# A change to a kernel

A Trainium2 kernel in Tile for eight cores. Each change is traced through the code before it is run; then its result is given, and at the end why.

## The reference

~~~python
import numpy as np
import jax
import jax.numpy as jnp
def _softmax(x, axis=-1):
    return jax.nn.softmax(x, axis=axis)
def _gelu(x):
    return jax.nn.gelu(x, approximate=True)
def _silu(x):
    return jax.nn.silu(x)
def _sigmoid(x):
    return jax.nn.sigmoid(x)
def _layernorm(x, axis=-1, eps=1e-05):
    m = jnp.mean(x, axis=axis, keepdims=True)
    v = jnp.var(x, axis=axis, keepdims=True)
    return (x - m) / jnp.sqrt(v + eps)
def _scatter_add(tgt, idx, src, axis=0):
    return tgt.at[idx].add(src)
def _segment_sum(src, seg, n):
    return jax.ops.segment_sum(src, seg, n)
kernel_name = 'mk_flamingo_gated_d1_seqx_r8_244991'
def setup_float32(seed: int=0):
    np.random.seed(seed)
    _w = jnp.asarray
    def _rec_inputs():
        import jax
        import jax.numpy as jnp
        _rk = jax.random.key(0)
        x = 7.22e-05 + 1 * jax.random.normal(jax.random.fold_in(_rk, 1), (2, 512, 128), jnp.float32)
        _lenS = 512 - jax.random.randint(jax.random.fold_in(_rk, 7), (2,), 0, max(1, 512 // 4) + 1, jnp.int32)
        _lenS2 = 154 - jax.random.randint(jax.random.fold_in(_rk, 8), (2,), 0, max(1, 154 // 4) + 1, jnp.int32)
        _ctx_768P = jax.random.normal(jax.random.fold_in(_rk, 11), (2, 16, 96), jnp.float32)
        _ctx_768c = jax.random.dirichlet(jax.random.fold_in(_rk, 511), 0.3 * jnp.ones((16,), jnp.float32), (2, 154))
        _ctx_768t = jnp.einsum('bsk,bkd->bsd', _ctx_768c, _ctx_768P)
        _ctx_768t = _ctx_768t * jax.lax.rsqrt(jnp.mean(jnp.square(_ctx_768t)) + 1e-12) * 0.953939
        ctx_768 = -0.000191848 + 0.999787 * (_ctx_768t + 0.3 * jax.random.normal(jax.random.fold_in(_rk, 611), (2, 154, 96), jnp.float32))
        _g = jax.random.normal(jax.random.fold_in(_rk, 9001), (2, 1), jnp.float32)
        _g = jnp.sign(_g) * jnp.maximum(jnp.abs(_g), 1.0) + (_g == 0) * 1.0
        g_xattn = _g[0]
        g_ffn = _g[1]
        return (x, ctx_768, g_xattn, g_ffn)
    x, ctx_768, g_xattn, g_ffn = _rec_inputs()
    def _L0_xattn_setup():
        import jax, jax.numpy as jnp
        import numpy as np
        NUM_HEADS = 16
        CLAMP = 10000.0
        key = jax.random.key(0)
        ks = jax.random.split(key, 8)
        B, Nq, Nkv, Cq, Ckv = (4, 256, 256, 128, 96)
        s_q = 1.0 / np.sqrt(Cq)
        s_kv = 1.0 / np.sqrt(Ckv)
        return {'query': jax.random.normal(ks[0], (B, Nq, Cq), jnp.float32), 'key_value': jax.random.normal(ks[1], (B, Nkv, Ckv), jnp.float32), 'Wq': jax.random.normal(ks[2], (Cq, Cq), jnp.float32) * s_q, 'bq': jnp.zeros((Cq,), jnp.float32), 'Wk': jax.random.normal(ks[3], (Ckv, Cq), jnp.float32) * s_kv, 'bk': jnp.zeros((Cq,), jnp.float32), 'Wv': jax.random.normal(ks[4], (Ckv, Cq), jnp.float32) * s_kv, 'bv': jnp.zeros((Cq,), jnp.float32), 'Wo': jax.random.normal(ks[5], (Cq, Cq), jnp.float32) * s_q, 'bo': jnp.zeros((Cq,), jnp.float32)}
    _L0_xattn_all = _L0_xattn_setup()
    _L0_xattn_in = {k: v for k, v in _L0_xattn_all.items() if k in ('Wq', 'bq', 'Wk', 'bk', 'Wv', 'bv', 'Wo', 'bo')}
    del _L0_xattn_all
    def _L0_ffn_setup():
        import jax, jax.numpy as jnp
        import numpy as np
        NUM_EXPERTS = 8
        N_EMBD = 128
        D_FF = 4 * N_EMBD
        B, S = (4, 256)
        key = jax.random.key(0)
        ks = jax.random.split(key, 6)
        x = jax.random.normal(ks[0], (B, S, N_EMBD), dtype=jnp.float32)
        gate_w = jax.random.normal(ks[1], (N_EMBD, NUM_EXPERTS), dtype=jnp.float32) * 0.02
        w1 = jax.random.normal(ks[2], (NUM_EXPERTS, N_EMBD, D_FF), dtype=jnp.float32) * 0.02
        b1 = jnp.zeros((NUM_EXPERTS, D_FF), dtype=jnp.float32)
        w2 = jax.random.normal(ks[3], (NUM_EXPERTS, D_FF, N_EMBD), dtype=jnp.float32) * 0.02
        b2 = jnp.zeros((NUM_EXPERTS, N_EMBD), dtype=jnp.float32)
        return {'x': x, 'gate_w': gate_w, 'w1': w1, 'b1': b1, 'w2': w2, 'b2': b2}
    _L0_ffn_all = _L0_ffn_setup()
    _L0_ffn_in = {k: v for k, v in _L0_ffn_all.items() if k in ('gate_w', 'w1', 'b1', 'w2', 'b2')}
    del _L0_ffn_all
    return {'x': x, 'ctx_768': ctx_768, 'g_xattn': g_xattn, 'g_ffn': g_ffn, 'L0_xattn_Wq': _L0_xattn_in['Wq'], 'L0_xattn_bq': _L0_xattn_in['bq'], 'L0_xattn_Wk': _L0_xattn_in['Wk'], 'L0_xattn_bk': _L0_xattn_in['bk'], 'L0_xattn_Wv': _L0_xattn_in['Wv'], 'L0_xattn_bv': _L0_xattn_in['bv'], 'L0_xattn_Wo': _L0_xattn_in['Wo'], 'L0_xattn_bo': _L0_xattn_in['bo'], 'L0_ffn_gate_w': _L0_ffn_in['gate_w'], 'L0_ffn_w1': _L0_ffn_in['w1'], 'L0_ffn_b1': _L0_ffn_in['b1'], 'L0_ffn_w2': _L0_ffn_in['w2'], 'L0_ffn_b2': _L0_ffn_in['b2']}
def reference_float32(x, ctx_768, g_xattn, g_ffn, L0_xattn_Wq, L0_xattn_bq, L0_xattn_Wk, L0_xattn_bk, L0_xattn_Wv, L0_xattn_bv, L0_xattn_Wo, L0_xattn_bo, L0_ffn_gate_w, L0_ffn_w1, L0_ffn_b1, L0_ffn_w2, L0_ffn_b2):
    import jax
    import jax.numpy as jnp
    def _L0_xattn_ref(query, key_value, Wq, bq, Wk, bk, Wv, bv, Wo, bo):
        import jax, jax.numpy as jnp
        import numpy as np
        NUM_HEADS = 16
        CLAMP = 10000.0
        B, Nq, Cq = query.shape
        Nkv = key_value.shape[1]
        H = NUM_HEADS
        D = Cq // H
        scale = D ** (-0.5)
        q = (query @ Wq + bq).reshape(B, Nq, H, D).transpose(0, 2, 1, 3)
        k = (key_value @ Wk + bk).reshape(B, Nkv, H, D).transpose(0, 2, 1, 3)
        v = (key_value @ Wv + bv).reshape(B, Nkv, H, D).transpose(0, 2, 1, 3)
        attn = jnp.einsum('bhqd,bhkd->bhqk', q, k) * scale
        attn = jnp.clip(attn, -CLAMP, CLAMP)
        attn = jax.nn.softmax(attn, axis=-1)
        attn = jnp.where(jnp.any(jnp.isnan(attn)), jnp.asarray(1.0 / Nkv, attn.dtype), attn)
        x = jnp.einsum('bhqk,bhkd->bqhd', attn, v).reshape(B, Nq, Cq)
        return x @ Wo + bo
    def _L0_ffn_ref(x, gate_w, w1, b1, w2, b2):
        import jax, jax.numpy as jnp
        import numpy as np
        NUM_EXPERTS = 8
        N_EMBD = 128
        D_FF = 4 * N_EMBD
        B, S = (4, 256)
        Bb, Ss, D = x.shape
        x_flat = x.reshape(-1, D)
        router_logits = x_flat @ gate_w
        router_probs = jax.nn.softmax(router_logits, axis=-1)
        expert_idx = jnp.argmax(router_probs, axis=-1)
        expert_w = jnp.take_along_axis(router_probs, expert_idx[:, None], axis=1)[:, 0]
        out = jnp.zeros_like(x_flat)
        for e in range(NUM_EXPERTS):
            h = jax.nn.gelu(x_flat @ w1[e] + b1[e], approximate=False)
            y = h @ w2[e] + b2[e]
            sel = expert_idx == e
            out = out + jnp.where(sel, expert_w, 0.0)[:, None] * y
        return out.reshape(Bb, Ss, D)
    x = x + jnp.tanh(g_xattn[0]) * _L0_xattn_ref(_layernorm(x, axis=-1), ctx_768, L0_xattn_Wq, L0_xattn_bq, L0_xattn_Wk, L0_xattn_bk, L0_xattn_Wv, L0_xattn_bv, L0_xattn_Wo, L0_xattn_bo)
    x = x + jnp.tanh(g_ffn[0]) * _L0_ffn_ref(_layernorm(x, axis=-1), L0_ffn_gate_w, L0_ffn_w1, L0_ffn_b1, L0_ffn_w2, L0_ffn_b2)
    return x
_drawn_inputs = setup_float32
def setup_float32(seed=0):
    import zlib
    import numpy as np
    out = dict(_drawn_inputs(seed))
    spreads = {'L0_xattn_bq': (0.0, 0.492),
     'L0_xattn_bk': (0.0, 0.8),
     'L0_xattn_bv': (0.0, 0.1),
     'L0_xattn_bo': (0.0, 0.1),
     'L0_ffn_b1': (0.0, 0.8),
     'L0_ffn_b2': (0.0, 0.52)}
    factors = {'L0_ffn_gate_w': 3.443, 'L0_ffn_w1': 6.788, 'L0_ffn_w2': 6.158}
    for name, (base, spread) in spreads.items():
        noise = np.random.default_rng([zlib.crc32(name.encode()), seed]).standard_normal(out[name].shape)
        drawn = base * np.exp(spread * noise) if base else spread * noise
        out[name] = jnp.asarray(drawn.astype(out[name].dtype))
    for name, factor in factors.items():
        out[name] = (out[name] * factor).astype(out[name].dtype)
    return out
def setup_inputs():
    return {k: jnp.asarray(v).astype(jnp.bfloat16) for k, v in setup_float32(0).items()}
def reference(**inputs):
    out = reference_float32(**{k: v.astype(jnp.float32) for k, v in inputs.items()})
    return jax.tree.map(lambda v: v.astype(jnp.bfloat16), out)
~~~

## The kernel

This version passes the check below.

~~~python
from concourse import mybir
BF = mybir.dt.bfloat16
F16 = mybir.dt.float16
F32 = mybir.dt.float32
AF = mybir.ActivationFunctionType
OP = mybir.AluOpType
AX = mybir.AxisListType
ET = mybir.EngineType
def input_shard_spec():
    return {
        "x": ("core_a", ("core_b", "hbm"), None),
        "ctx_768": ("core_a", None, None),
    }
def kernel(tc, ins, outs):
    nc = tc.nc
    out = outs[0]
    pe, dve, act, pool, sp = nc.tensor, nc.vector, nc.scalar, nc.gpsimd, nc.sync
    with tc.sbuf_pool(name="sb", bufs=1) as sb, tc.psum_pool(name="ps", bufs=1) as ps:
        def S(shape, dt, name):
            return sb.tile(shape, dt, name=name)
        def P(shape, dt, name, bank):
            return ps.tile(shape, dt, name=name, offset=bank * 2048)
        ident = S([128, 128], BF, "ident")
        onesb = S([128, 128], BF, "onesb")
        cmat = S([128, 128], BF, "cmat")
        x_s = S([128, 128], BF, "x_s")
        c_s = S([77, 192], BF, "c_s")
        wk = S([97, 128], BF, "wk")
        wv = S([97, 128], BF, "wv")
        wq = S([128, 128], BF, "wq")
        wo = S([128, 128], BF, "wo")
        bq = S([128, 1], BF, "bq")
        bqf = S([128, 1], F32, "bqf")
        bo = S([128, 1], BF, "bo")
        gw = S([128, 8], BF, "gw")
        g2 = S([128, 2], BF, "g2")
        w1 = S([128, 8, 512], BF, "w1")
        w2 = S([128, 8, 4, 128], BF, "w2")
        b1z = S([128, 512], BF, "b1z")
        b2z = S([128, 128], BF, "b2z")
        eps = S([128, 1], F32, "eps")
        cT = S([97, 256], BF, "cT")
        Vm = S([128, 4, 160], F16, "Vm")
        Vr = S([128, 544], F16, "Vr")
        OM = S([128, 160], F16, "OM")
        OR = S([128, 544], F16, "OR")
        ohP = S([128, 4, 32], F16, "ohP")
        mask = S([128, 4], F32, "mask")
        w1_d = ins["L0_ffn_w1"].rearrange("e d h -> d e h")
        w2_d = ins["L0_ffn_w2"].rearrange("e (p c) d -> p e (c d)", c=4)
        Km = [S([128, 128], F16, f"Km{j}") for j in range(4)]
        Pm = [S([128, 4, 128], BF, f"Pm{j}") for j in range(5)]
        sc = float(8 ** -0.5)
        M = S([128, 264], F16, "M")
        KmR = S([128, 4, 32], F16, "KmR")
        with tc.manual_schedule(engines={ET.PE, ET.Activation, ET.DVE, ET.Pool, ET.SP}):
            act.preload_act_table_set("natural_log_exp_and_others")
            dve.memset(onesb[:], 1.0)
            sp.dma_start(out=x_s[:], in_=ins["x"][0, :, :])
            sp.dma_start(out=wq[:], in_=ins["L0_xattn_Wq"][:, :])
            sp.dma_start(out=c_s[:], in_=ins["ctx_768"][0, :, :].rearrange("(p t) d -> p (t d)", t=2))
            sp.dma_start(out=wk[0:96, :], in_=ins["L0_xattn_Wk"][:, :])
            sp.dma_start(out=bq[:], in_=ins["L0_xattn_bq"][:].unsqueeze(1))
            sp.dma_start(out=wv[0:96, :], in_=ins["L0_xattn_Wv"][:, :])
            sp.dma_start(out=g2[:, 0:1], in_=ins["g_xattn"][:].unsqueeze(0).to_broadcast([128, 1]))
            sp.dma_start(out=g2[:, 1:2], in_=ins["g_ffn"][:].unsqueeze(0).to_broadcast([128, 1]))
            sp.dma_start(out=wo[:], in_=ins["L0_xattn_Wo"][:, :])
            pool.affine_select(ident[:], onesb[:], pattern=[[-1, 128]], compare_op=OP.is_equal, fill=0.0, base=0, channel_multiplier=1)
            pool.dma_start(out=wk[96:97, :], in_=ins["L0_xattn_bk"][:].unsqueeze(0))
            pool.dma_start(out=wv[96:97, :], in_=ins["L0_xattn_bv"][:].unsqueeze(0))
            pool.memset(b1z[:], -1e30)
            pool.dma_start(out=gw[:], in_=ins["L0_ffn_gate_w"][:, :])
            pool.dma_start(out=bo[:], in_=ins["L0_xattn_bo"][:].unsqueeze(1))
            for g in range(4):
                (sp, pool)[g % 2].dma_start(out=b1z[34 * g : 34 * g + 2, :], in_=ins["L0_ffn_b1"][2 * g : 2 * g + 2, :])
            pool.dma_start(out=b2z[0:8, :], in_=ins["L0_ffn_b2"][:, :])
            pool.memset(OR[:], 0.0)
            for g in range(4):
                pool.memset(OR[32 * g : 32 * g + 26, :].rearrange("p (c f) -> p c f", f=136)[:, :, 32 * g : 32 * g + 8], 1.0)
            pool.memset(ohP[:], 0.0)
            for i in range(4):
                e = slice(2 * i, 2 * i + 2)
                sp.dma_start(out=w1[:, e, :], in_=w1_d[:, e, :])
                sp.dma_start(out=w2[:, e, :, :].rearrange("p e c d -> p e (c d)"), in_=w2_d[:, e, :])
            dve.memset(eps[:], 1e-5)
            dve.memset(cT[:], 0.0)
            dve.memset(cT[96:97, 0:128], 1.0)
            dve.memset(cT[96:97, 128:256].rearrange("p (g k) -> p g k", g=4)[:, :, 0:26], 1.0)
            dve.memset(Vm[:], 0.0)
            dve.memset(OM[:], 0.0)
            dve.memset(OM[:].rearrange("p (j f) -> p j f", f=40)[:, :, 0:8], 1.0)
            dve.memset(Vr[:], 0.0)
            dve.tensor_reduce(mask[:], ident[:].rearrange("p (q j d) -> p j q d", q=4, j=4), AX.XY, OP.add)
            act.activation(cmat[:], ident[:], AF.Copy, bias=-1.0 / 128)
            act.activation(M[:, 0:128], ident[:], AF.Copy, bias=-1.0 / 128)
            act.activation(M[:, 136:264], ident[:], AF.Copy)
            def dummy(k, t):
                for _ in range(k):
                    pe.matmul(t, lhsT=onesb[:], rhs=onesb[:])
            p_R = P([128, 4, 128], F32, "p_R", 4)
            p_d = p_R[:, 0, :]
            dummy(14, p_d)
            p_xT = P([128, 128], BF, "p_xT", 0)
            pe.transpose(p_xT[:], x_s[:], ident[:])
            st1 = S([128, 6], F32, "st1")
            ag1 = S([128, 2], F32, "ag1")
            dve.bn_stats(st1[:], x_s[:])
            dve.bn_aggr(ag1[:], st1[:])
            xT = S([128, 128], BF, "xT")
            dummy(2, p_d)
            act.activation(xT[:], p_xT[:], AF.Copy)
            p_cs = P([128, 128], F32, "p_cs", 3)
            pe.matmul(p_cs[:], lhsT=onesb[:], rhs=wq[:])
            ln1 = S([128, 1], F32, "ln1")
            rs1 = S([128, 1], F32, "rs1")
            act.activation(ln1[:], ag1[:, 1:2], AF.Ln, bias=eps[:])
            ncs = S([128, 128], F32, "ncs")
            act.activation(ncs[:], p_cs[:], AF.Copy, scale=-1.0)
            act.activation(rs1[:], ln1[:], AF.Exp, scale=-0.5)
            p_XW = P([128, 128], F32, "p_XW", 2)
            dummy(1, p_d)
            pe.matmul(p_XW[:], lhsT=xT[:], rhs=wq[:])
            p_cT = P([96, 160], BF, "p_cT", 1)
            pe.transpose(p_cT[:, 0:77], c_s[:, 0:96], ident[0:77, 0:77])
            pe.transpose(p_cT[:, 80:157], c_s[:, 96:192], ident[0:77, 0:77])
            XW = S([128, 128], F16, "XW")
            dve.scalar_tensor_tensor(XW[:], ncs[:], ag1[:, 0:1], p_XW[:], OP.mult, OP.add)
            dg1 = S([128, 128], F16, "dg1")
            dve.tensor_scalar(dg1[:], ident[:], rs1[:], None, OP.mult)
            cTv = p_cT[:].rearrange("p (t k) -> p t k", t=2)
            act.activation(cT[0:96, 0:128].rearrange("p (t k) -> p t k", t=2), cTv[:, :, 0:64], AF.Copy)
            act.activation(
                cT[0:96, 128:256].rearrange("p (g k) -> p g k", g=4)[:, :, 0:26].rearrange("p g (t k) -> p g t k", t=2),
                cTv[:, :, 64:77].unsqueeze(1).to_broadcast([96, 4, 2, 13]),
                AF.Copy,
            )
            p_Q = P([128, 128], F32, "p_Q", 5)
            p_K = P([128, 160], F32, "p_K", 7)
            dummy(5, p_d)
            pe.matmul(p_K[:, 0:128], lhsT=wk[:], rhs=cT[:, 0:128], skip_group_check=True)
            pe.matmul(p_Q[:], lhsT=XW[:], rhs=dg1[:])
            pe.matmul(p_K[:, 128:160], lhsT=wk[:], rhs=cT[:, 128:160], skip_group_check=True)
            act.activation(bqf[:], bq[:], AF.Copy)
            QT = S([128, 128], F16, "QT")
            act.activation(QT[:], p_Q[:], AF.Identity, bias=bqf[:])
            for j in range(2):
                dve.tensor_scalar(Km[j][:], p_K[:, 0:128], mask[:, j : j + 1], None, OP.mult)
            p_V = P([128, 256], F32, "p_V", 6)
            dummy(2, p_d)
            pe.matmul(p_V[:, 0:128], lhsT=cT[:, 0:128], rhs=wv[:])
            pe.matmul(p_V[:, 128:256], lhsT=cT[:, 128:256], rhs=wv[:])
            p_S = P([128, 4, 512], F32, "p_S", 0)
            def scores(j0):
                for j in (j0, j0 + 1):
                    for q in range(4):
                        s = slice(32 * q, 32 * q + 32)
                        pe.matmul(p_S[:, q, 128 * j : 128 * j + 128], lhsT=Km[j][s, 0:128], rhs=QT[s, :])
            p_O = P([128, 128], F32, "p_O", 5)
            p_Z = P([128, 128], F32, "p_Z", 6)
            def exp(j):
                if j < 4:
                    act.activation(Pm[j][:], p_S[:, :, 128 * j : 128 * j + 128], AF.Exp, scale=sc)
                else:
                    act.activation(Pm[4][:], p_R[:], AF.Exp, scale=sc)
            def values(j):
                if j < 4:
                    kw = dict(start=j == 0, stop=j == 3, skip_group_check=True)
                    for q in range(4):
                        s = slice(32 * q, 32 * q + 32)
                        pe.matmul(p_Z[s, :], lhsT=OM[:, 32 * j : 32 * j + 32], rhs=Pm[j][:, q, :], **kw)
                    for q in range(4):
                        s = slice(32 * q, 32 * q + 32)
                        pe.matmul(p_O[s, :], lhsT=Vm[:, q, 32 * j : 32 * j + 32], rhs=Pm[j][:, q, :], **kw)
                else:
                    kw = dict(start=False, stop=False, skip_group_check=True)
                    for c in range(4):
                        pe.matmul(p_Z[:], lhsT=OR[:, 128 * c : 128 * c + 128], rhs=Pm[4][:, c, :], **kw)
                        pe.matmul(p_O[:], lhsT=Vr[:, 128 * c : 128 * c + 128], rhs=Pm[4][:, c, :], **kw)
            ga = S([128, 2], F32, "ga")
            gsn = S([128, 2], F32, "gsn")
            gt = S([128, 2], F32, "gt")
            ge = S([128, 2], F32, "ge")
            gd = S([128, 2], F32, "gd")
            gr = S([128, 2], F32, "gr")
            gn = S([128, 2], F32, "gn")
            woT = S([128, 128], BF, "woT")
            WoM = S([128, 264], F16, "WoM")
            boM = S([1, 264], F16, "boM")
            dummy(2, p_d)
            scores(0)
            exp(0)
            dve.tensor_copy(
                Vm[:].rearrange("p q (j f) -> p q j f", f=40)[:, :, :, 0:8],
                p_V[:, 0:128].rearrange("p (q j d) -> p q j d", q=4, j=4),
            )
            dve.scalar_tensor_tensor(
                KmR[:],
                p_K[:, 128:160].unsqueeze(1).to_broadcast([128, 4, 32]),
                1.0,
                mask[:].unsqueeze(2).to_broadcast([128, 4, 32]),
                OP.mult,
                OP.mult,
            )
            for j in range(2, 4):
                dve.tensor_scalar(Km[j][:], p_K[:, 0:128], mask[:, j : j + 1], None, OP.mult)
            for c in range(4):
                for g in range(4):
                    s = slice(32 * g, 32 * g + 32)
                    pe.matmul(p_R[s, c, :], lhsT=KmR[s, c, :], rhs=QT[s, :], tile_position=(32 * g, 32 * g))
            exp(1)
            for g in range(4):
                s = slice(32 * g, 32 * g + 32)
                o = Vr[s, :].rearrange("p (c f) -> p c f", f=136)[:, :, 32 * g : 32 * g + 8]
                i = p_V[s, 128 + 32 * g : 160 + 32 * g].rearrange("p (c d) -> p c d", c=4)
                dve.tensor_copy(o, i)
            p_oT = P([128, 128], BF, "p_oT", 7)
            pe.transpose(p_oT[:], wo[:], ident[:])
            dve.tensor_copy(woT[:], p_oT[:])
            dve.scalar_tensor_tensor(ga[:], g2[:], -1.0, g2[:], OP.mult, OP.max)
            dve.tensor_scalar(gsn[:], g2[:], 0.0, 2.0, OP.is_ge, OP.mult)
            values(0)
            p_g = P([128, 8], F32, "p_g", 7)
            pe.matmul(p_g[:], lhsT=cmat[:], rhs=gw[:])
            dve.tensor_scalar(M[:, 128:136], p_g[:], 0.5, None, OP.mult)
            exp(4)
            act.activation(ge[:], ga[:], AF.Exp, scale=-2.0)
            scores(2)
            values(1)
            exp(2)
            dve.tensor_scalar(gd[:], ge[:], 1.0, None, OP.add)
            dve.tensor_scalar(gn[:], ge[:], -1.0, 1.0, OP.mult, OP.add)
            dve.reciprocal(gr[:], gd[:])
            dve.scalar_tensor_tensor(gn[:], gsn[:], -1.0, gn[:], OP.add, OP.mult)
            dve.tensor_tensor(gt[:], gn[:], gr[:], OP.mult)
            p_wm = P([128, 264], F32, "p_wm", 7)
            pe.matmul(p_wm[:], lhsT=woT[:], rhs=M[:])
            dve.tensor_scalar(WoM[:], p_wm[:], gt[:, 0:1], None, OP.mult)
            p_bo = P([1, 264], F32, "p_bo", 4)
            pe.matmul(p_bo[:], lhsT=bo[:], rhs=M[:])
            dve.tensor_scalar(boM[:], p_bo[:], gt[0:1, 0:1], None, OP.mult)
            values(4)
            exp(3)
            values(2)
            p_h = [P([128, 4, 128], F32, f"p_h{i}", i) for i in range(4)]
            p_d = p_h[3][:, 0, :]
            values(3)
            lnZ = S([128, 128], F32, "lnZ")
            rZ = S([128, 128], F32, "rZ")
            oT = S([128, 128], F16, "oT")
            act.activation(lnZ[:], p_Z[:], AF.Ln)
            act.activation(rZ[:], lnZ[:], AF.Exp, scale=-1.0)
            dve.tensor_tensor(oT[:], p_O[:], rZ[:], OP.mult)
            p_C = P([128, 128], F32, "p_C", 7)
            p_X = P([128, 136], F32, "p_X", 4)
            for t, c in ((p_C, slice(0, 128)), (p_X, slice(128, 264))):
                pe.matmul(t[:], lhsT=xT[:], rhs=M[:, c], start=True, stop=False)
                pe.matmul(t[:], lhsT=onesb[0:1, :], rhs=boM[:, c], start=False, stop=False)
            dummy(6, p_d)
            for t, c in ((p_C, slice(0, 128)), (p_X, slice(128, 264))):
                pe.matmul(t[:], lhsT=oT[:], rhs=WoM[:, c], start=False, stop=True)
            dummy(16, p_d)
            sq = S([128, 128], F32, "sq")
            ssq = S([128, 1], F32, "ssq")
            ln2 = S([128, 1], F32, "ln2")
            rs2 = S([128, 1], F32, "rs2")
            act.activation(sq[:], p_C[:], AF.Square, accum_out=ssq[:])
            act.activation(ln2[:], ssq[:], AF.Ln, scale=1.0 / 128, bias=eps[:])
            x1 = S([128, 128], F16, "x1")
            act.activation(x1[:], p_C[:], AF.Copy)
            act.activation(rs2[:], ln2[:], AF.Exp, scale=-0.5)
            act.preload_act_table_set("gelu_and_others")
            mx = S([128, 1], F32, "mx")
            oh = S([128, 8], F32, "oh")
            mA = S([128, 2], F32, "mA")
            dve.tensor_reduce(mx[:], p_X[:, 0:8], AX.X, OP.max)
            dve.tensor_scalar(oh[:], p_X[:, 0:8], mx[:], None, OP.is_equal)
            dve.tensor_reduce(mA[:], oh[:].rearrange("p (i t) -> p t i", t=2), AX.X, OP.max)
            dve.tensor_copy(ohP[:, :, 0:8], oh[:].unsqueeze(1).to_broadcast([128, 4, 8]))
            p_oh = P([128, 128], F32, "p_oh", 7)
            pe.matmul(p_oh[:], lhsT=ohP[:].rearrange("p g e -> p (g e)"), rhs=ident[:])
            dg2 = [S([128, 128], F16, f"dg2{t}") for t in range(2)]
            xnT = [S([128, 128], F16, f"xnT{t}") for t in range(2)]
            for t in range(2):
                dve.tensor_scalar(dg2[t][:], ident[:], rs2[:], mA[:, t : t + 1], OP.mult, OP.mult)
            p_n = [P([128, 128], F32, f"p_n{t}", (5, 6)[t]) for t in range(2)]
            for t in range(2):
                pe.matmul(p_n[t][:], lhsT=x1[:], rhs=dg2[t][:])
            ohT = S([128, 128], F16, "ohT")
            dve.tensor_copy(ohT[:], p_oh[:])
            for t in range(2):
                dve.tensor_copy(xnT[t][:], p_n[t][:])
            b1v = b1z[:].rearrange("p (m c) -> p m c", c=4)
            for c in range(4):
                for i in range(4):
                    s = slice(32 * i, 32 * i + 8)
                    pe.matmul(p_h[i][:, c, :], lhsT=b1v[s, :, c], rhs=ohT[s, :], start=c == 0, stop=False, skip_group_check=True)
            hx = S([128, 1], F32, "hx")
            dve.scalar_tensor_tensor(hx[:], mx[:], -1.0, rs2[:], OP.mult, OP.mult)
            th = S([128, 8], F32, "th")
            act.activation(th[:], p_X[:, 0:8], AF.Tanh, scale=rs2[:], bias=hx[:])
            td = S([128, 8], F32, "td")
            tr = S([128, 8], F32, "tr")
            te = S([128, 8], F32, "te")
            ts = S([128, 1], F32, "ts")
            tw = S([128, 1], F32, "tw")
            sg = S([128, 1], F32, "sg")
            gAB = S([128, 2], F32, "gAB")
            x1r = S([128, 128], F32, "x1r")
            dve.tensor_copy(x1r[:], p_X[:, 8:136])
            dve.tensor_scalar(td[:], th[:], -1.0, 1.0, OP.mult, OP.add)
            dve.reciprocal(tr[:], td[:])
            dve.scalar_tensor_tensor(te[:], th[:], 1.0, tr[:], OP.add, OP.mult)
            dve.tensor_reduce(ts[:], te[:], AX.X, OP.add)
            dve.reciprocal(tw[:], ts[:])
            dve.tensor_tensor(sg[:], tw[:], gt[:, 1:2], OP.mult)
            dve.tensor_scalar(gAB[:], mA[:], sg[:], None, OP.mult)
            p_B = P([128, 128], F32, "p_B", 7)
            base = S([128, 128], F32, "base")
            h = []
            for i in range(4):
                for t in range(2):
                    w1v = w1[:, 2 * i + t, :].rearrange("p (m c) -> p m c", c=4)
                    for c in range(4):
                        pe.matmul(p_h[i][:, c, :], lhsT=w1v[:, :, c], rhs=xnT[t][:], start=False, stop=t == 1 and c == 3, skip_group_check=True)
                hi = S([128, 4, 128], BF, f"h{i}")
                act.activation(hi[:], p_h[i][:], AF.Gelu)
                h.append(hi)
            pe.matmul(p_B[:], lhsT=ohT[0:8, :], rhs=b2z[0:8, :])
            dve.scalar_tensor_tensor(base[:], p_B[:], sg[:], x1r[:], OP.mult, OP.add)
            p_Y = [P([128, 128], F32, f"p_Y{t}", (5, 6)[t]) for t in range(2)]
            for i, t in ((0, 0), (0, 1), (1, 0), (1, 1), (2, 0), (3, 0), (2, 1), (3, 1)):
                for c in range(4):
                    pe.matmul(p_Y[t][:], lhsT=h[i][:, c, :], rhs=w2[:, 2 * i + t, c, :], start=i == 0 and c == 0, stop=i == 3 and c == 3)
            accA = S([128, 128], F32, "accA")
            acc = S([128, 128], BF, "mine")
            dve.scalar_tensor_tensor(accA[:], p_Y[0][:], gAB[:, 0:1], base[:], OP.mult, OP.add)
            dve.scalar_tensor_tensor(acc[:], p_Y[1][:], gAB[:, 1:2], accA[:], OP.mult, OP.add)
        every = S([128, 1024], BF, "every")
        with tc.collective(replica_groups=[list(range(8))], shared_outs=[every[:]], sems=1) as cc:
            (recv,) = cc.sems
            cc.remote_dma_broadcast_einops(every[:], acc[:], remote_sem=recv, repeat="R (p f) d -> S (R p) (f d)", sizes={"f": 8})
            cc.wait_inc(recv, 16, acquire=[every[:]])
        nc.sync.dma_start(out=out[:, :, :].flatten().rearrange("(p f) -> p f", p=128), in_=every[:])
~~~

## The check

Each version is built for the chip and then run in the instruction-level simulator with its race detector on. The run must end, and the outputs must be finite and agree with the reference within bounds. A version can fail by a data race, a semaphore race, a deadlock, NaN or inf, wrong values, a read of memory that it has not written, or a refusal by the build. The simulator fills memory that was never written with NaN and refuses most reads of bytes that still belong to an earlier tile. Tile gives a tile its slot at its first write; tiles of one tag take their slots in the order in which the code first writes them, while other ready work may be reordered; a deadlock over slots is found when the kernel is built. The race detector takes semaphore waits and drains, with what follows from them, as order. Queue order serves between TensorE's matmuls and transposes, except in the row-tile case below; on another engine it does not order a compute instruction's write after an earlier compute instruction's read, whatever the distance. It also counts as data races, when nothing orders them, two engines on one PSUM bank and 32-partition quadrant, reads included; two matmuls from different row tiles of one tiling mode into one bank and quadrant; and two Pool instructions in which different Q7 cores both read or both write the same 16 partitions, the cores being counted from each operand's start partition. A wait on an engine's compute instruction covers its earlier compute instructions. Most reads of SBUF or PSUM bytes last written under another tensor's name are refused, padding included.

## Change 1, to the kernel above

~~~diff
--- before.py
+++ after.py
@@ -1,4 +1,5 @@
 from concourse import mybir
+from concourse.replica_groups import get_cc_xor_peer_info
 BF = mybir.dt.bfloat16
 F16 = mybir.dt.float16
 F32 = mybir.dt.float32
@@ -335,9 +336,22 @@
             acc = S([128, 128], BF, "mine")
             dve.scalar_tensor_tensor(accA[:], p_Y[0][:], gAB[:, 0:1], base[:], OP.mult, OP.add)
             dve.scalar_tensor_tensor(acc[:], p_Y[1][:], gAB[:, 1:2], accA[:], OP.mult, OP.add)
-        every = S([128, 1024], BF, "every")
-        with tc.collective(replica_groups=[list(range(8))], shared_outs=[every[:]], sems=1) as cc:
+        gath = nc.dram_tensor("gath", [1024, 128], BF)
+        recvd = 0
+        with tc.collective(replica_groups=[list(range(8))], shared_outs=[gath[:, :]], sems=1) as cc:
             (recv,) = cc.sems
-            cc.remote_dma_broadcast_einops(every[:], acc[:], remote_sem=recv, repeat="R (p f) d -> S (R p) (f d)", sizes={"f": 8})
-            cc.wait_inc(recv, 16, acquire=[every[:]])
-        nc.sync.dma_start(out=out[:, :, :].flatten().rearrange("(p f) -> p f", p=128), in_=every[:])
+            for arm in tc.SwitchCoreId([ET.Pool], n=128):
+                rank = arm.logical % 8
+                to = get_cc_xor_peer_info(arm.logical, rank)
+                cc.remote_dma(
+                    gath[128 * rank : 128 * rank + 128, :],
+                    acc[:],
+                    remote_sem=recv,
+                    pid=to.peer_pid,
+                    routing_id=to.peer_routing_id,
+                    dma_engine_mask=to.peer_dma_mask,
+                )
+                if rank == 0:
+                    total = sum(bin(get_cc_xor_peer_info(arm.logical, r).peer_dma_mask).count("1") for r in range(8))
+                    cc.wait_inc(recv, total, acquire=[gath[:, :]])
+        nc.sync.dma_start(out=out[:, :, :].flatten().rearrange("(p f) -> p f", p=128), in_=gath[:, :].flatten().rearrange("(p f) -> p f", p=128))
~~~

### Trace

1. The hunks, in order.
 - Import: adds `get_cc_xor_peer_info`, a host-side helper.
 - Tail, first part: removes the SBUF tile `every` [128, 1024] and adds a DRAM tensor `gath` [1024, 128] in bf16. `recvd = 0` is also added.
 - Collective: `shared_outs` becomes `gath[:, :]`, with the same single semaphore `recv`. The broadcast to all cores becomes one `cc.remote_dma` per core inside `tc.SwitchCoreId([ET.Pool], n=128)`. `cc.wait_inc` moves under `if rank == 0:` with a computed count.
 - Output: the Sync DMA reads `gath` instead of `every`.
 - PSUM banks and everything inside `manual_schedule` are unchanged.

2. `recvd = 0`: no later printed line reads it, so it emits nothing.

3. Does the new layout keep the order of tokens?
 - Before, `"R (p f) d -> S (R p) (f d)"` with f=8 put token 8p+f of core R at partition 16R+p, columns 128f to 128f+127. The flat element of token t is therefore (128R + t)·128.
 - Now `gath[128 * rank : 128 * rank + 128, :]` receives `acc` [128, 128], so row 128R+t starts at the same flat element.
 - The final copy views both sides as `(p f)` with p=128, giving f=1024 and 131072 elements. `out` is 2·512·128 = 131072.
 - Rank 0 writes rows 0-127, rank 3 rows 384-511 and rank 7 rows 896-1023. The blocks are disjoint and cover `gath`, so shape and order agree.

4. Are the operands legal? `acc` is an SBUF tile of 128 partitions in bf16, and the destination is bf16 DRAM, so the DMA has no cast. Rows of 256 B are contiguous. The Trainium skill's DMA page has DMAs issued from GpSimd moving data between SBUF and HBM, and none of these operands is in PSUM. The final DMA is plain DRAM to DRAM from the Sync queue, also an ordinary copy. The body of `remote_dma` is not printed, so its own argument checks remain open.

5. Who writes `acc` before the Pool DMA reads it? `dve.scalar_tensor_tensor(acc[:], p_Y[1][:], ...)` is the last DVE write. The remote DMA stands outside the manual block, where Tile tracks the write-to-read dependency across engines. `acc` is not rewritten afterwards. This read closes on Tile's tracking of tile accesses.

6. Which core receives? The arm computes `rank = arm.logical % 8`, then `to = get_cc_xor_peer_info(arm.logical, rank)`. Read by its name, the helper gives the peer at logical XOR rank. By hand:
 - logical 0: rank 0, peer 0 XOR 0 = 0.
 - logical 1: rank 1, peer 1 XOR 1 = 0.
 - logical 5: rank 5, peer 5 XOR 5 = 0.
 - logical 7: rank 7, peer 7 XOR 7 = 0.
 - logical 13: rank 5, peer 13 XOR 5 = 8, the first core of its own eight.

 Every core therefore sends to the first core of its group. The guard `if rank == 0:` around the wait agrees with that reading: only that core expects arrivals. The removed `remote_dma_broadcast_einops(every[:], ...)` had written the full array on every core.

7. Can the count on rank 0 hang or be met early? `total` sums the set bits of `peer_dma_mask` over r = 0 to 7 as seen from rank 0. Sender r uses the mask of `get_cc_xor_peer_info(r, r)`.
 - If the masks of the pair (0, r) have equal popcounts, the arrivals equal `total`. The passing code's 16 for eight senders would correspond to two increments from each.
 - The mask values are not printed. The Trainium skill's DMA page says each participating engine's last descriptor is a strongly ordered +1, landing after that engine's data, so a sum of popcounts is a coherent count.
 - There is a single wait on `recv`, met only by the full sum, so no partial set of senders can satisfy it. Nothing printed makes the count differ.

8. Is rank 0's read of `gath` ordered? `cc.wait_inc(recv, total, acquire=[gath[:, :]])` acquires all of `gath`, and the Sync DMA reads that same tensor afterwards. Tile can order the Sync read behind the Pool wait, across the switch. On core 0 all eight blocks have landed before the copy. No race shows there.

9. What do cores 1 to 7 read? The final line `nc.sync.dma_start(out=..., in_=gath[...])` stands outside the switch and outside the `if`, so it runs on all eight cores.
 - On core 3, the only `cc.remote_dma` it issues targets core 0's `gath`. No core sends to core 3, because step 6 gives peer 0 for every logical id from 0 to 7.
 - No other line writes `gath`: no memset, no local copy of `acc`. Even the rows 384-511 that core 3 computed are sent away only.
 - Core 3 has no wait either, and none would help, since no write is coming. The same holds for cores 1, 2, 4, 5, 6 and 7.
 - `gath` there is freshly allocated DRAM, which the simulator fills with NaN. The copy moves 131072 NaN values into that core's `out`.

10. Could those outputs go unread? `input_shard_spec` names shards for `x` and `ctx_768` only, and no printed line limits the output to one core. The passing code produces the whole `out` on every core. Which core's `out` is compared is not printed. If only core 0's is compared, step 8 says its values are right, and a pass remains possible. If all are compared, seven outputs are NaN.

11. Is there any hang from the asymmetric wait? Cores 1 to 7 skip the wait and proceed. Core 0 waits on senders that wait for no data from it in the printed lines. No cycle appears.

12. Weighing. Core 0 is consistent in layout, count and ordering. The fault is certain on every schedule for cores 1 to 7: `gath` is copied to `out` with no writer. It would surface as NaN in the outputs, unless the simulator first stops at the read of unwritten DRAM. Second in rank is an unseen builder check on the remote DMA or the switch; third is a mask count that disagrees. The forecast is NaN in the outputs of the cores that received nothing, with a residual chance of a pass if only core 0's output is compared.

Verdict before the run: it produces NaN or inf (chance of passing: 30 in 100).

### Result

The version produced NaN or inf.

~~~text
concourse.bass_interp.WorkerFailure: Worker process crashed during simulation: 3 (exit code 1), 4 (exit code 1), 5 (exit code 1), 6 (exit code 1)
Worker 3 raised bass_rust.NonfiniteError: gath has 131072 nan elements, 100%
(The other workers' errors are in this exception's `raised`, and on stderr.)
~~~

## Trying a fix

Step 9 found it: worker 3's 131072 NaN elements, 100%, are its whole 1024 × 128 `gath`. The single `to = get_cc_xor_peer_info(arm.logical, rank)` set it off. Each core must send its block to all eight peers and announce its own arrivals.

~~~diff
--- before.py
+++ after.py
@@ -343,15 +343,15 @@
             for arm in tc.SwitchCoreId([ET.Pool], n=128):
                 rank = arm.logical % 8
-                to = get_cc_xor_peer_info(arm.logical, rank)
-                cc.remote_dma(
-                    gath[128 * rank : 128 * rank + 128, :],
-                    acc[:],
-                    remote_sem=recv,
-                    pid=to.peer_pid,
-                    routing_id=to.peer_routing_id,
-                    dma_engine_mask=to.peer_dma_mask,
-                )
-                if rank == 0:
-                    total = sum(bin(get_cc_xor_peer_info(arm.logical, r).peer_dma_mask).count("1") for r in range(8))
-                    cc.wait_inc(recv, total, acquire=[gath[:, :]])
+                for x in range(8):
+                    to = get_cc_xor_peer_info(arm.logical, x)
+                    cc.remote_dma(
+                        gath[128 * rank : 128 * rank + 128, :],
+                        acc[:],
+                        remote_sem=recv,
+                        pid=to.peer_pid,
+                        routing_id=to.peer_routing_id,
+                        dma_engine_mask=to.peer_dma_mask,
+                    )
+                total = sum(bin(get_cc_xor_peer_info(arm.logical, r).peer_dma_mask).count("1") for r in range(8))
+                cc.wait_inc(recv, total, acquire=[gath[:, :]])
         nc.sync.dma_start(out=out[:, :, :].flatten().rearrange("(p f) -> p f", p=128), in_=gath[:, :].flatten().rearrange("(p f) -> p f", p=128))
~~~

With XOR 0 to 7, every core's `gath` receives eight disjoint 128-row blocks, and the Sync copy waits for the announced total in every arm. The row offset stays the sender's rank, so token order holds. The open risks are a remote DMA whose increments differ from its mask's popcount, unequal masks within a pair, and eight sends per arm meeting a limit of the build. The first two would show as a hang or a semaphore race; a pass is likelier. Chance of passing: 69 in 100.

The patched version passed the check.

The run confirms that eight sends per core fill `gath` everywhere and that the announced counts are met; the patched version was not run on a chip. It cures the fault and gives up the gather to one core: each core now sends eight blocks, not one. The Sync copy stands after the join, not in an arm: it waits for the largest count over the arms, up to which the join pads the others.

## Why change 1 failed

The check fills memory that was never written with NaN, and a read placed after the switch runs on every core. Before the change, the broadcast pushed every sender's block into every core's `every`, so the same unconditional copy had data wherever it ran.

The wait cannot help: a dependent after the join waits for the largest count over the arms, and the join pads the others, so a core that receives nothing goes on without data.

On a chip, core 0's result would be complete and the other cores would copy stale bytes into their outputs (not run).

The trace in hindsight. The forecast was right. Step 9 decided it with "No other line writes `gath`".

Step 8's "Tile can order the Sync read behind the Pool wait" is false: here `cc.wait_inc` on `recv`, without `block_collective=True`, executes nothing on Pool, and the Sync read itself waits for the count. Step 9's "Core 3 has no wait either" and step 11's "Cores 1 to 7 skip the wait" are false for the same reason: the read after the join carries the wait on every core, and on cores 1 to 7 the join's padding meets it with no data landed.

Steps 10 and 12 are false in "a pass remains possible" and "a residual chance of a pass if only core 0's output is compared": the crash comes from reading `gath` on worker 3, not from comparing outputs. Step 9's "The copy moves 131072 NaN values into that core's `out`" is false in the simulator for the same reason: it stopped at `gath`. Which cores' outputs are compared stays open, since the patched version fills `gath` on all of them.

Step 6 took the XOR from the helper's name; the failing result supports it for core 2, and the patched version's pass agrees with it. Step 7 left the mask values open; that pass shows that the counts summed from them are met.

To carry over. When a broadcast to all cores becomes a gather to one, check that each later read of the gathered buffer is also confined to the core that receives it, or that something else fills the buffer on the other cores, because a read outside every arm and `tc.If` runs on every core.
